# A change to a kernel

A Trainium2 kernel in raw Bass. Each change is traced through the code before it is run; then its result is given, and at the end why.

## The inputs

From the reference program:

~~~python
kernel_name = 'mk_adj_resnorm_d1_adj_r2_04b736'
_drawn_inputs = setup_inputs
def setup_inputs(seed: int=0):
    np.random.seed(seed)
    _w = jnp.asarray
    def _rec_inputs():
        import jax
        import jax.numpy as jnp
        _gk = jax.random.key(seed)
        x = 7.22e-05 + 1 * jax.random.normal(jax.random.fold_in(_gk, 1), (16, 512, 256), jnp.float32)
        _w = (1.0 + jnp.arange(512, dtype=jnp.float32)) ** (-0.5)
        _w = _w / _w.mean()
        _pij = jnp.clip(0.00390625 * _w[:, None] * _w[None, :], 0.0, 1.0)
        _a = jax.random.uniform(jax.random.fold_in(_gk, 2), (512, 512)) < _pij
        _a = jnp.logical_or(_a, jnp.swapaxes(_a, -1, -2))
        _a = jnp.logical_or(_a, jnp.eye(512, dtype=bool))
        _af = _a.astype(jnp.float32)
        _af = _af * jax.random.uniform(jax.random.fold_in(_gk, 3), (512, 512), jnp.float32, 0.05, 0.00390622)
        adj = _af
        return (x, adj)
    x, adj = _rec_inputs()
    def _L0_gnn_setup():
        import jax, jax.numpy as jnp
        import numpy as np
        B, N, D, T = (64, 128, 256, 3)
        def _lin(v, W, b):
            return jnp.einsum('...i,oi->...o', v, W) + b
        key = jax.random.key(seed)
        ks = jax.random.split(key, 12)
        s2 = 1.0 / np.sqrt(2 * D)
        s1 = 1.0 / np.sqrt(D)
        return {'x': jax.random.normal(ks[0], (B, N, D), jnp.float32), 'in_mat': jax.random.uniform(ks[1], (N, N), jnp.float32) / N, 'out_mat': jax.random.uniform(ks[2], (N, N), jnp.float32) / N, 'w3_w': jax.random.normal(ks[3], (D, 2 * D), jnp.float32) * s2, 'w3_b': jnp.zeros((D,), jnp.float32), 'u3_w': jax.random.normal(ks[4], (D, D), jnp.float32) * s1, 'u3_b': jnp.zeros((D,), jnp.float32), 'w4_w': jax.random.normal(ks[5], (D, 2 * D), jnp.float32) * s2, 'w4_b': jnp.zeros((D,), jnp.float32), 'w5_w': jax.random.normal(ks[6], (D, 2 * D), jnp.float32) * s2, 'w5_b': jnp.zeros((D,), jnp.float32), 'u5_w': jax.random.normal(ks[7], (D, D), jnp.float32) * s1, 'u5_b': jnp.zeros((D,), jnp.float32)}
    _L0_gnn_all = _L0_gnn_setup()
    _L0_gnn_in = {k: v for k, v in _L0_gnn_all.items() if k in ('w3_w', 'w3_b', 'u3_w', 'u3_b', 'w4_w', 'w4_b', 'w5_w', 'w5_b', 'u5_w', 'u5_b')}
    del _L0_gnn_all
    return {'x': x, 'adj': adj, 'L0_gnn_w3_w': _L0_gnn_in['w3_w'], 'L0_gnn_w3_b': _L0_gnn_in['w3_b'], 'L0_gnn_u3_w': _L0_gnn_in['u3_w'], 'L0_gnn_u3_b': _L0_gnn_in['u3_b'], 'L0_gnn_w4_w': _L0_gnn_in['w4_w'], 'L0_gnn_w4_b': _L0_gnn_in['w4_b'], 'L0_gnn_w5_w': _L0_gnn_in['w5_w'], 'L0_gnn_w5_b': _L0_gnn_in['w5_b'], 'L0_gnn_u5_w': _L0_gnn_in['u5_w'], 'L0_gnn_u5_b': _L0_gnn_in['u5_b']}
def setup_inputs(seed=0):
    import zlib
    import numpy as np
    out = dict(_drawn_inputs(seed))
    spreads = {'L0_gnn_w3_b': (0.0, 0.462),
     'L0_gnn_u3_b': (0.0, 0.409),
     'L0_gnn_w4_b': (0.0, 0.8),
     'L0_gnn_w5_b': (0.0, 0.1),
     'L0_gnn_u5_b': (0.0, 0.1)}
    factors = {'L0_gnn_w3_w': 3.969, 'L0_gnn_w4_w': 8.0}
    for name, (base, spread) in spreads.items():
        noise = np.random.default_rng([zlib.crc32(name.encode()), seed]).standard_normal(out[name].shape)
        drawn = base * np.exp(spread * noise) if base else spread * noise
        out[name] = jnp.asarray(drawn.astype(out[name].dtype))
    for name, factor in factors.items():
        out[name] = (out[name] * factor).astype(out[name].dtype)
    return out
~~~

## The kernel

This version passes the check below.

~~~python
from contextlib import ExitStack
import concourse.bass as bass
from concourse import mybir
def gated_graph_steps_kernel(nc: bass.Bass, x, adj, w3_w, w3_b, u3_w, u3_b, w4_w, w4_b,
                             w5_w, w5_b, u5_w, u5_b, out):
    F32 = mybir.dt.float32
    F32R = mybir.dt.float32r
    ALU = mybir.AluOpType
    ACT = mybir.ActivationFunctionType
    P = 128
    B, N, D = x.shape
    STEPS = 3
    SLOTS = 2
    PAIRS = B // SLOTS
    UNITS = STEPS * SLOTS
    NT = N // P
    DT = D // P
    HALVES = 2
    EPS = 1e-5
    LAST_STEP = UNITS - SLOTS
    QUAD = 32
    QUADS = P // QUAD
    MOVES = QUADS
    assert NT == QUADS and DT == HALVES and N == 512 and PAIRS >= 3
    def half(p, k, j):
        return 2 * UNITS * p + (2 * k + j + 1)
    def part(p, s, j):
        return 2 * SLOTS * p + (2 * s + j + 1)
    def once(p, s):
        return SLOTS * p + (s + 1)
    def summed(p, s, t):
        return SLOTS * NT * (p + 1) + (NT * s + t + 1)
    def stored(p):
        return 16 * (p + 1)
    def moved(p, k):
        return 16 * MOVES * STEPS * p + 16 * MOVES * (k // SLOTS + 1)
    def x_moved(p):
        return 16 * MOVES * (p + 1)
    ctx = ExitStack()
    with ctx:
        def sb(name, shape, dt=F32):
            return ctx.enter_context(nc.sbuf_tensor(name, shape, dt))
        def sem(name):
            return ctx.enter_context(nc.semaphore(name))
        adjT_hi = sb("adjT_hi", [P, NT, N], F32R)
        adjT_lo = sb("adjT_lo", [P, NT, N], F32R)
        WEIGHTS = ("u3", "w4", "w3", "w5", "u5")
        wT_hi = {w: sb(f"{w}T_hi", [P, DT, D], F32R) for w in WEIGHTS}
        wT_lo = {w: sb(f"{w}T_lo", [P, DT, D], F32R) for w in WEIGHTS}
        BIASES = ("w3", "w4", "w5", "u3", "u5")
        bias_in = sb("bias_in", [P, len(BIASES), DT])
        bias = sb("bias", [P, 3, DT])
        ident = sb("ident", [P, P])
        minus_half = sb("minus_half", [P, NT])
        table_scratch = sb("table_scratch", [P, 1])
        x_in = [sb(f"x_in{s}", [P, NT, D]) for s in range(SLOTS)]
        x_mixed = [sb(f"x_mixed{s}", [P, NT, D]) for s in range(SLOTS)]
        x_res = [sb(f"x_res{s}", [P, NT, D]) for s in range(SLOTS)]
        x_blocks = [sb(f"x_blocks{s}", [P, NT * D]) for s in range(SLOTS)]
        h_blocks = [sb(f"h_blocks{s}", [P, NT * D]) for s in range(SLOTS)]
        nat = [sb(f"nat{s}", [P, NT * D]) for s in range(SLOTS)]
        nat_hi = [sb(f"nat_hi{s}", [P, NT * D], F32R) for s in range(SLOTS)]
        nat_lo = [sb(f"nat_lo{s}", [P, NT * D], F32R) for s in range(SLOTS)]
        hT = [sb(f"hT{s}", [P, DT, N]) for s in range(SLOTS)]
        hT_hi = [sb(f"hT_hi{s}", [P, DT, N], F32R) for s in range(SLOTS)]
        hT_lo = [sb(f"hT_lo{s}", [P, DT, N], F32R) for s in range(SLOTS)]
        y = [sb(f"y{s}", [P, NT, D]) for s in range(SLOTS)]
        stats = [sb(f"stats{s}", [P, NT, 6]) for s in range(SLOTS)]
        moments = [sb(f"moments{s}", [P, NT, 2]) for s in range(SLOTS)]
        var_eps = [sb(f"var_eps{s}", [P, NT]) for s in range(SLOTS)]
        rstd = [sb(f"rstd{s}", [P, NT]) for s in range(SLOTS)]
        aT_hi = sb("aT_hi", [P, DT, N], F32R)
        aT_lo = sb("aT_lo", [P, DT, N], F32R)
        u_sb = sb("u_sb", [P, DT, N])
        r_sb = sb("r_sb", [P, DT, N])
        z_sb = sb("z_sb", [P, DT, N])
        v_sb = sb("v_sb", [P, DT, N])
        rh = sb("rh", [P, DT, N])
        rh_hi = sb("rh_hi", [P, DT, N], F32R)
        rh_lo = sb("rh_lo", [P, DT, N], F32R)
        change = sb("change", [P, DT, N])
        adj_in = sb("adj_in", [P, NT, N])
        w_in = {"w3": v_sb, "w4": r_sb, "w5": z_sb,
                "u3": change[:, 0, :].rearrange("p (t d) -> p t d", t=DT),
                "u5": change[:, 1, :].rearrange("p (t d) -> p t d", t=DT)}
        w_sum = {"w4": rh[:, 0, :].rearrange("p (t d) -> p t d", t=DT),
                 "w3": rh[:, 1, :].rearrange("p (t d) -> p t d", t=DT),
                 "w5": u_sb[:, 0, :].rearrange("p (t d) -> p t d", t=DT)}
        w_nat = {**w_sum, "u3": w_in["u3"], "u5": w_in["u5"]}
        banks = [ctx.enter_context(nc.psum_tensor(f"bank{i}", [P, N], F32)) for i in range(8)]
        u_bank, ra_bank, z_bank, v_bank = banks[0:2], banks[2:4], banks[4:6], banks[6:8]
        PREP = [("adj", 0, 4), ("adj", 1, 5), ("adj", 2, 6), ("adj", 3, 7),
                ("u3", 0, 4), ("w4", 0, 5), ("w3", 0, 6), ("w5", 0, 7), ("u5", 0, 0)]
        x_loaded = [sem(f"x_loaded{s}") for s in range(SLOTS)]
        x_mixed_loaded = [sem(f"x_mixed_loaded{s}") for s in range(SLOTS)]
        x_kept = [sem(f"x_kept{s}") for s in range(SLOTS)]
        hT_moved = [sem(f"hT_moved{s}") for s in range(SLOTS)]
        nat_moved = [sem(f"nat_moved{s}") for s in range(SLOTS)]
        y_stored = [sem(f"y_stored{s}") for s in range(SLOTS)]
        adj_loaded = sem("adj_loaded")
        w_loaded = {w: sem(f"{w}_loaded") for w in WEIGHTS}
        bias_loaded = sem("bias_loaded")
        prep_done = sem("prep_done")
        u_done = sem("u_done")
        r_done = sem("r_done")
        z_done = sem("z_done")
        v_done = sem("v_done")
        a_done = sem("a_done")
        prep_hi = sem("prep_hi")
        u_copied = sem("u_copied")
        r_ready = sem("r_ready")
        z_ready = sem("z_ready")
        v_ready = sem("v_ready")
        rh_hi_ready = sem("rh_hi_ready")
        h_hi_ready = sem("h_hi_ready")
        nat_hi_ready = sem("nat_hi_ready")
        a_hi_ready = sem("a_hi_ready")
        w_added = sem("w_added")
        prep_lo = sem("prep_lo")
        bias_ready = sem("bias_ready")
        r_summed = sem("r_summed")
        z_summed = sem("z_summed")
        rh_ready = sem("rh_ready")
        rh_lo_ready = sem("rh_lo_ready")
        diff_ready = sem("diff_ready")
        change_ready = sem("change_ready")
        h_ready = sem("h_ready")
        h_blocks_ready = sem("h_blocks_ready")
        x_blocks_ready = sem("x_blocks_ready")
        h_lo_ready = sem("h_lo_ready")
        nat_lo_ready = sem("nat_lo_ready")
        a_lo_ready = sem("a_lo_ready")
        y_summed = sem("y_summed")
        moments_ready = sem("moments_ready")
        var_ready = sem("var_ready")
        y_ready = sem("y_ready")
        scratch_ready = sem("scratch_ready")
        ident_zero = sem("ident_zero")
        ident_ready = sem("ident_ready")
        exponent_ready = sem("exponent_ready")
        rstd_ready = sem("rstd_ready")
        x_rows = x.rearrange("b (t p) d -> b p t d", p=P)
        x_mixed_rows = x.rearrange("b (p t) d -> b p t d", p=P)
        out_rows = out.rearrange("b (t p) d -> b p t d", p=P)
        HALF = NT * D // HALVES
        def flat_half(t, j):
            return t[:, j * HALF:(j + 1) * HALF]
        def by_quads(t, j):
            return t[:, :].rearrange("p (c a i) -> p a c i", a=QUADS, i=QUAD)[:, 2 * j:2 * j + 2]
        def nat_half(t, j):
            return t[:, :].rearrange("p (a c i) -> p a c i", a=QUADS, i=QUAD)[:, 2 * j:2 * j + 2]
        def flat(t):
            return t[:, :, :].rearrange("p t d -> p (t d)")
        block = ctx.enter_context(nc.Block())
        @block.sync
        def _(sp):
            def move_h(p, k):
                s = k % SLOTS
                sp.wait_ge(h_blocks_ready, half(p, k, 1))
                for a in range(QUADS):
                    sp.dma_start(nat[s][:, a * D:(a + 1) * D],
                                 h_blocks[s][a * QUAD:(a + 1) * QUAD, :].rearrange("j (b x) -> j b x", b=QUADS)
                                 ).then_inc(nat_moved[s], 16)
            def move_x(p, s):
                sp.wait_ge(x_blocks_ready, part(p, s, 1))
                for q in range(QUADS):
                    sp.dma_start(hT[s][:, :, q * P:(q + 1) * P],
                                 x_blocks[s][q * QUAD:(q + 1) * QUAD, :].rearrange("i (a d n) -> i a d n",
                                                                                  a=QUADS, d=DT)
                                 ).then_inc(hT_moved[s], 16)
            def load_x(b, s):
                sp.dma_start(x_in[s][:, :, :], x_rows[b]).then_inc(x_loaded[s], 16)
                sp.dma_start(x_mixed[s][:, :, :], x_mixed_rows[b]).then_inc(x_mixed_loaded[s], 16)
            load_x(0, 0)
            sp.dma_start(adj_in[:, :, :], adj.rearrange("(t p) m -> p t m", p=P)).then_inc(adj_loaded, 16)
            load_x(1, 1)
            for w, src in (("w3", w3_w), ("w5", w5_w)):
                sp.dma_start(w_in[w][:, :, :], src.rearrange("(t p) i -> p t i", p=P)).then_inc(w_loaded[w], 16)
            for s in range(SLOTS):
                move_x(0, s)
            def pair(p, last):
                sp.wait_ge(y_summed, summed(p - 1, 1, NT - 1))
                for s in range(SLOTS):
                    sp.dma_start(x_res[s][:, :, :], x_in[s][:, :, :]).then_inc(x_kept[s], 16)
                if not last:
                    sp.wait_ge(x_kept[0], 16 * p + 16)
                    sp.wait_ge(x_kept[1], 16 * p + 16)
                    sp.wait_ge(nat_lo_ready, half(p, 1, 1))
                    sp.wait_ge(x_blocks_ready, part(p, 1, 1))
                    for s in range(SLOTS):
                        load_x(SLOTS * p + (SLOTS + s), s)
                for k in range(UNITS):
                    move_h(p, k)
                    if k >= LAST_STEP and not last:
                        move_x(p + 1, k % SLOTS)
                for s in range(SLOTS):
                    sp.wait_ge(y_ready, once(p, s))
                    sp.dma_start(out_rows[SLOTS * p + s], y[s][:, :, :]).then_inc(y_stored[s], 16)
            with sp.Fori(0, PAIRS - 1) as p:
                pair(p, False)
            pair(PAIRS - 1, True)
            for s in range(SLOTS):
                sp.wait_ge(y_stored[s], stored(PAIRS))
        @block.gpsimd
        def _(pool):
            nc.gpsimd.memset(table_scratch[:, :], 0.0).then_inc(scratch_ready, 1)
            pool.sem_inc(y_summed, SLOTS * NT)
            for s in range(SLOTS):
                pool.sem_inc(y_stored[s], 16)
            nc.gpsimd.memset(ident[:, :], 0.0).then_inc(ident_zero, 1)
            pool.wait_ge(ident_zero, 1)
            nc.gpsimd.affine_select(out=ident[:, :], in_=ident[:, :], compare_op=ALU.not_equal, fill=1.0, base=0,
                                    pattern=[[-1, P]], channel_multiplier=1).then_inc(ident_ready, 1)
            for i, src in enumerate((w3_b, w4_b, w5_b, u3_b, u5_b)):
                pool.dma_start(bias_in[:, i, :], src.rearrange("(t p) -> p t", p=P),
                               allow_slow_non_contiguous=True).then_inc(bias_loaded, 16)
            nc.gpsimd.memset(minus_half[:, :], -0.5).then_inc(exponent_ready, 1)
            pool.wait_ge(exponent_ready, 1)
            def pair(p):
                for s in range(SLOTS):
                    pool.wait_ge(var_ready, once(p, s))
                    nc.gpsimd.tensor_tensor(rstd[s][:, :], var_eps[s][:, :], minus_half[:, :],
                                            ALU.pow).then_inc(rstd_ready, 1)
            with pool.Fori(0, PAIRS) as p:
                pair(p)
        @block.tensor
        def _(pe):
            def product(bank, w_hi, w_lo, m_hi, m_lo, first, last):
                nc.tensor.matmul(bank[:, :], w_hi, m_hi, start=first, stop=False)
                nc.tensor.matmul(bank[:, :], w_hi, m_lo, start=False, stop=False)
                return nc.tensor.matmul(bank[:, :], w_lo, m_hi, start=False, stop=last)
            def weigh(bank, w, j, m_hi, m_lo, first=True, last=True):
                for d in range(DT):
                    cols = slice(j * P, (j + 1) * P)
                    done = product(bank, wT_hi[w][:, d, cols], wT_lo[w][:, d, cols], m_hi[:, d, :], m_lo[:, d, :],
                                   first and d == 0, last and d == DT - 1)
                return done
            def adjacency(p, k, j, first=False):
                s = k % SLOTS
                if not first:
                    pe.wait_ge(r_ready, half(p, k - 1, j))
                for t in range(NT):
                    if j == 0 and t == 0:
                        pe.wait_ge(nat_lo_ready, half(p, k, 1))
                    if j == 0 and first:
                        pe.wait_ge(prep_lo, t + 1)
                    hi, lo = (n[s][:, t * D + j * P:t * D + (j + 1) * P] for n in (nat_hi, nat_lo))
                    done = product(ra_bank[j], hi, lo, adjT_hi[:, t, :], adjT_lo[:, t, :], t == 0, t == NT - 1)
                done.then_inc(a_done, 1)
            def prepare(q):
                what, i, bank = PREP[q]
                if what == "adj":
                    tiles = [adj_in[:, t, i * P:(i + 1) * P] for t in range(NT)]
                else:
                    tiles = [w_nat[what][:, t, d * P:(d + 1) * P] for d in range(DT) for t in range(DT)]
                for n, tile in enumerate(tiles):
                    done = nc.tensor.transpose(banks[bank][:, n * P:(n + 1) * P], tile, ident[:, :])
                done.then_inc(prep_done, 1)
            pe.wait_ge(ident_ready, 1)
            pe.wait_ge(adj_loaded, 16)
            for q in range(4):
                prepare(q)
            adjacency(0, 0, 0, first=True)
            for q in range(4, len(PREP)):
                if PREP[q][0] in w_sum:
                    pe.wait_ge(w_added, 1 + list(w_sum).index(PREP[q][0]))
                else:
                    pe.wait_ge(w_loaded[PREP[q][0]], 16)
                prepare(q)
            adjacency(0, 0, 1, first=True)
            pe.wait_ge(prep_lo, len(PREP))
            def pair(p, last):
                for k in range(UNITS):
                    s = k % SLOTS
                    pe.wait_ge(h_lo_ready, half(p, k, 1))
                    for j in range(HALVES):
                        weigh(u_bank[j], "u3", j, hT_hi[s], hT_lo[s]).then_inc(u_done, 1)
                    pe.wait_ge(a_lo_ready, half(p, k, 1))
                    for j in range(HALVES):
                        weigh(ra_bank[j], "w4", j, aT_hi, aT_lo).then_inc(r_done, 1)
                    if k > 0:
                        pe.wait_ge(z_ready, half(p, k - 1, 1))
                    for j in range(HALVES):
                        weigh(z_bank[j], "w3", j, aT_hi, aT_lo).then_inc(z_done, 1)
                    if k > 0:
                        pe.wait_ge(v_ready, half(p, k - 1, 1))
                    for j in range(HALVES):
                        weigh(v_bank[j], "w5", j, aT_hi, aT_lo, last=False)
                    pe.wait_ge(rh_lo_ready, half(p, k, 1))
                    for j in range(HALVES):
                        weigh(v_bank[j], "u5", j, rh_hi, rh_lo, first=False).then_inc(v_done, 1)
                    if k < UNITS - 1 or not last:
                        for j in range(HALVES):
                            adjacency(p, k + 1, j)
                if not last:
                    pe.wait_ge(z_ready, half(p, UNITS - 1, 1))
                    pe.wait_ge(v_ready, half(p, UNITS - 1, 1))
            with pe.Fori(0, PAIRS - 1) as p:
                pair(p, False)
            pair(PAIRS - 1, True)
        @block.scalar
        def _(act):
            for w, src in (("u3", u3_w), ("w4", w4_w), ("u5", u5_w)):
                act.dma_start(w_in[w][:, :, :], src.rearrange("(t p) i -> p t i", p=P)).then_inc(w_loaded[w], 16)
            def state_hi(p, k, s, j):
                nc.scalar.copy(hT_hi[s][:, j, :], hT[s][:, j, :]).then_inc(h_hi_ready, 1)
            def x_state_hi(p, s):
                act.wait_ge(hT_moved[s], x_moved(p))
                for j in range(HALVES):
                    state_hi(p, s, s, j)
            def new_rows(p, s):
                act.wait_ge(x_loaded[s], 16 * p + 16)
                for j in range(HALVES):
                    nc.scalar.copy(flat_half(nat_hi[s], j), flat_half(flat(x_in[s]), j)).then_inc(nat_hi_ready, 1)
            def a_high(p, k, j):
                act.wait_ge(a_done, half(p, k, j))
                nc.scalar.copy(aT_hi[:, j, :], ra_bank[j][:, :]).then_inc(a_hi_ready, 1)
            def load_table():
                nc.scalar.activation(table_scratch[:, :], table_scratch[:, :], ACT.Sigmoid)
            act.wait_ge(scratch_ready, 1)
            load_table()
            new_rows(0, 0)
            for q, (what, i, bank) in enumerate(PREP):
                if q == 4:
                    x_state_hi(0, 0)
                    a_high(0, 0, 0)
                act.wait_ge(prep_done, q + 1)
                dst = adjT_hi[:, i, :] if what == "adj" else flat(wT_hi[what])
                nc.scalar.copy(dst, banks[bank][:, :]).then_inc(prep_hi, 1)
            a_high(0, 0, 1)
            new_rows(0, 1)
            act.wait_ge(bias_ready, 3)
            act.wait_ge(prep_lo, len(PREP))
            def pair(p, last):
                def candidate(k):
                    for j in range(HALVES):
                        act.wait_ge(v_done, half(p, k, j))
                        nc.scalar.activation(v_sb[:, j, :], v_bank[j][:, :], ACT.Tanh,
                                             bias=bias[:, 2, j:j + 1]).then_inc(v_ready, 1)
                for k in range(UNITS):
                    s = k % SLOTS
                    for j in range(HALVES):
                        act.wait_ge(u_done, half(p, k, j))
                        nc.scalar.copy(u_sb[:, j, :], u_bank[j][:, :]).then_inc(u_copied, 1)
                    if 0 < k <= LAST_STEP:
                        for j in range(HALVES):
                            act.wait_ge(h_ready, half(p, k - 1, j))
                            state_hi(p, k + 1, 1 - s, j)
                    for j in range(HALVES):
                        act.wait_ge(r_summed, half(p, k, j))
                        nc.scalar.activation(r_sb[:, j, :], ra_bank[j][:, :], ACT.Sigmoid,
                                             bias=bias[:, 1, j:j + 1]).then_inc(r_ready, 1)
                    for j in range(HALVES):
                        act.wait_ge(rh_ready, half(p, k, j))
                        nc.scalar.copy(rh_hi[:, j, :], rh[:, j, :]).then_inc(rh_hi_ready, 1)
                    for j in range(HALVES):
                        act.wait_ge(z_summed, half(p, k, j))
                        nc.scalar.activation(z_sb[:, j, :], z_bank[j][:, :], ACT.Sigmoid,
                                             bias=bias[:, 0, j:j + 1]).then_inc(z_ready, 1)
                    if 0 < k <= LAST_STEP:
                        act.wait_ge(nat_moved[1 - s], moved(p, k - 1))
                        for j in range(HALVES):
                            nc.scalar.copy(by_quads(nat_hi[1 - s], j),
                                           nat_half(nat[1 - s], j)).then_inc(nat_hi_ready, 1)
                    if k == 0:
                        x_state_hi(p, 1)
                    if k >= LAST_STEP and not last:
                        new_rows(p + 1, k % SLOTS)
                    if k == UNITS - 1 and not last:
                        x_state_hi(p + 1, 0)
                    candidate(k)
                    if k < UNITS - 1 or not last:
                        for j in range(HALVES):
                            a_high(p, k + 1, j)
            with act.Fori(0, PAIRS - 1) as p:
                load_table()
                pair(p, False)
            pair(PAIRS - 1, True)
        @block.vector
        def _(dve):
            def new_rows_low(p, s):
                for j in range(HALVES):
                    dve.wait_ge(nat_hi_ready, half(p, s, j))
                    nc.vector.tensor_tensor(flat_half(nat_lo[s], j), flat_half(flat(x_in[s]), j),
                                            flat_half(nat_hi[s], j), ALU.subtract).then_inc(nat_lo_ready, 1)
            def transpose_x(p, s):
                dve.wait_ge(x_mixed_loaded[s], 16 * p + 16)
                for d in range(DT):
                    nc.vector.transpose(
                        x_blocks[s][:, :].rearrange("p (a d r t) -> p d a t r", a=QUADS, d=DT, t=NT)[:, d],
                        x_mixed[s][:, :, :].rearrange("p t (d i a) -> p d a t i", d=DT, a=QUADS)[:, d],
                    ).then_inc(x_blocks_ready, 1)
            def state_low(p, k, s):
                for j in range(HALVES):
                    dve.wait_ge(h_hi_ready, half(p, k, j))
                    nc.vector.tensor_tensor(hT_lo[s][:, j, :], hT[s][:, j, :], hT_hi[s][:, j, :],
                                            ALU.subtract).then_inc(h_lo_ready, 1)
            def a_low(p, k, j):
                dve.wait_ge(a_hi_ready, half(p, k, j))
                nc.vector.tensor_tensor(aT_lo[:, j, :], ra_bank[j][:, :], aT_hi[:, j, :],
                                        ALU.subtract).then_inc(a_lo_ready, 1)
            def prepare_low(q):
                what, i, bank = PREP[q]
                hi, lo = (adjT_hi[:, i, :], adjT_lo[:, i, :]) if what == "adj" else \
                    (flat(wT_hi[what]), flat(wT_lo[what]))
                dve.wait_ge(prep_hi, q + 1)
                nc.vector.tensor_tensor(lo, banks[bank][:, :], hi, ALU.subtract).then_inc(prep_lo, 1)
            transpose_x(0, 0)
            new_rows_low(0, 0)
            for q in range(4):
                prepare_low(q)
            for w, total in w_sum.items():
                dve.wait_ge(w_loaded[w], 16)
                nc.vector.tensor_tensor(total, w_in[w][:, :, 0:D], w_in[w][:, :, D:2 * D],
                                        ALU.add).then_inc(w_added, 1)
            transpose_x(0, 1)
            dve.wait_ge(bias_loaded, 16 * len(BIASES))
            for i, (a, b) in enumerate((("w3", "u3"), ("w4", "u3"), ("w5", "u5"))):
                nc.vector.tensor_tensor(bias[:, i, :], bias_in[:, BIASES.index(a), :],
                                        bias_in[:, BIASES.index(b), :], ALU.add).then_inc(bias_ready, 1)
            a_low(0, 0, 0)
            for q in range(4, len(PREP)):
                prepare_low(q)
            state_low(0, 0, 0)
            a_low(0, 0, 1)
            new_rows_low(0, 1)
            def pair(p, first, last):
                def update(k):
                    s = k % SLOTS
                    def diff(j):
                        dve.wait_ge(v_ready, half(p, k, j))
                        nc.vector.tensor_tensor(change[:, j, :], v_sb[:, j, :], hT[s][:, j, :],
                                                ALU.subtract).then_inc(diff_ready, 1)
                    def gate(j):
                        dve.wait_ge(diff_ready, half(p, k, j))
                        dve.wait_ge(z_ready, half(p, k, j))
                        nc.vector.tensor_tensor(change[:, j, :], z_sb[:, j, :], change[:, j, :],
                                                ALU.mult).then_inc(change_ready, 1)
                    def add(j):
                        dve.wait_ge(change_ready, half(p, k, j))
                        nc.vector.tensor_tensor(hT[s][:, j, :], hT[s][:, j, :], change[:, j, :],
                                                ALU.add).then_inc(h_ready, 1)
                    def blocks(j):
                        dve.wait_ge(h_ready, half(p, k, j))
                        nc.vector.transpose(
                            h_blocks[s][:, :].rearrange("p (b t d i) -> p d b t i", b=QUADS, t=NT, d=DT)[:, j],
                            hT[s][:, j, :].rearrange("p (t j b) -> p b t j", t=NT, b=QUADS),
                        ).then_inc(h_blocks_ready, 1)
                    diff(0)
                    gate(0)
                    diff(1)
                    add(0)
                    gate(1)
                    blocks(0)
                    add(1)
                    blocks(1)
                def residual(p, s):
                    dve.wait_ge(y_stored[s], stored(p))
                    dve.wait_ge(x_kept[s], 16 * p + 16)
                    dve.wait_ge(nat_moved[s], moved(p, LAST_STEP + s))
                    h_rows = nat[s][:, :].rearrange("p (a t d i) -> p t d a i", a=QUADS, t=NT, d=DT)
                    for t in range(NT):
                        x_row, y_row = (n[s][:, t, :].rearrange("p (d a i) -> p d a i", d=DT, a=QUADS)
                                        for n in (x_res, y))
                        nc.vector.tensor_tensor(y_row, h_rows[:, t], x_row, ALU.add).then_inc(y_summed, 1)
                def statistics(p, s):
                    for t in range(NT):
                        dve.wait_ge(y_summed, summed(p, s, t))
                        nc.vector.bn_stats(stats[s][:, t, :], y[s][:, t, :])
                    dve.drain()
                    for t in range(NT):
                        done = nc.vector.bn_aggr(moments[s][:, t, :], stats[s][:, t, :])
                    done.then_inc(moments_ready, 1)
                    dve.wait_ge(moments_ready, once(p, s))
                    nc.vector.tensor_scalar(var_eps[s][:, :], moments[s][:, :, 1], EPS, None,
                                            ALU.add).then_inc(var_ready, 1)
                def normalise(p, s):
                    dve.wait_ge(rstd_ready, once(p, s))
                    for t in range(NT):
                        done = nc.vector.tensor_scalar(y[s][:, t, :], y[s][:, t, :], moments[s][:, t, 0:1],
                                                       rstd[s][:, t:t + 1], ALU.subtract, ALU.mult)
                    done.then_inc(y_ready, 1)
                for k in range(UNITS):
                    s = k % SLOTS
                    if k == UNITS - 1:
                        finish = (p, 0)
                    elif k == 0 and not first:
                        finish = (p - 1, 1)
                    else:
                        finish = None
                    for j in range(HALVES):
                        dve.wait_ge(r_done, half(p, k, j))
                        dve.wait_ge(u_copied, half(p, k, j))
                        nc.vector.tensor_tensor(ra_bank[j][:, :], ra_bank[j][:, :], u_sb[:, j, :],
                                                ALU.add).then_inc(r_summed, 1)
                    for j in range(HALVES):
                        dve.wait_ge(r_ready, half(p, k, j))
                        nc.vector.tensor_tensor(rh[:, j, :], r_sb[:, j, :], hT[s][:, j, :],
                                                ALU.mult).then_inc(rh_ready, 1)
                    for j in range(HALVES):
                        dve.wait_ge(rh_hi_ready, half(p, k, j))
                        nc.vector.tensor_tensor(rh_lo[:, j, :], rh[:, j, :], rh_hi[:, j, :],
                                                ALU.subtract).then_inc(rh_lo_ready, 1)
                    for j in range(HALVES):
                        dve.wait_ge(z_done, half(p, k, j))
                        nc.vector.tensor_tensor(z_bank[j][:, :], z_bank[j][:, :], u_sb[:, j, :],
                                                ALU.add).then_inc(z_summed, 1)
                    if 0 < k <= LAST_STEP:
                        state_low(p, k + 1, 1 - s)
                        for j in range(HALVES):
                            dve.wait_ge(nat_hi_ready, half(p, k + 1, j))
                            nc.vector.tensor_tensor(by_quads(nat_lo[1 - s], j), nat_half(nat[1 - s], j),
                                                    by_quads(nat_hi[1 - s], j),
                                                    ALU.subtract).then_inc(nat_lo_ready, 1)
                    if finish:
                        residual(*finish)
                        statistics(*finish)
                    if k == 0:
                        state_low(p, 1, 1)
                    if k in (2, 3) and not last:
                        transpose_x(p + 1, k - 2)
                    if k >= LAST_STEP and not last:
                        new_rows_low(p + 1, k % SLOTS)
                    if k == UNITS - 1 and not last:
                        state_low(p, UNITS, 0)
                    if finish:
                        normalise(*finish)
                    update(k)
                    if k < UNITS - 1 or not last:
                        for j in range(HALVES):
                            a_low(p, k + 1, j)
                if last:
                    residual(p, 1)
                    statistics(p, 1)
                    normalise(p, 1)
            pair(0, True, False)
            with dve.Fori(1, PAIRS - 1) as p:
                pair(p, False, False)
            pair(PAIRS - 1, False, True)
_INS = ['x', 'adj', 'L0_gnn_w3_w', 'L0_gnn_w3_b', 'L0_gnn_u3_w', 'L0_gnn_u3_b', 'L0_gnn_w4_w', 'L0_gnn_w4_b',
        'L0_gnn_w5_w', 'L0_gnn_w5_b', 'L0_gnn_u5_w', 'L0_gnn_u5_b']
_OUTS = [((16, 512, 256), 'float32')]
def kernel(**inputs):
    import numpy as _np
    import concourse.bacc as _bacc
    from concourse import mybir as _mybir
    from concourse.bass_utils import run_bass_kernel_spmd as _run
    nc = _bacc.Bacc("TRN2", target_bir_lowering=False, num_devices=1)
    arrays, args = {}, []
    for name in _INS:
        a = _np.ascontiguousarray(inputs[name])
        arrays[f"in_{name}_dram"] = a
        args.append(nc.dram_tensor(f"in_{name}_dram", a.shape, _mybir.dt.from_np(a.dtype), kind="ExternalInput").ap())
    for i, (shape, dtype) in enumerate(_OUTS):
        dt = _mybir.dt.from_np(_np.dtype(dtype))
        args.append(nc.dram_tensor(f"out_{i}_dram", shape, dt, kind="ExternalOutput").ap())
    gated_graph_steps_kernel(nc, *args)
    r = _run(nc, [arrays], core_ids=[0])
    return r.results[0]["out_0_dram"]
~~~

## The check

Each version is built for the chip and then run in the instruction-level simulator with its race detector on. The run must end, and the outputs must be finite and agree with the reference within bounds. A version can fail by a data race, a semaphore race, a deadlock, NaN or inf, wrong values, a read of memory that it has not written, or a refusal by the build. The simulator fills memory that was never written with NaN and refuses most reads of bytes that still belong to an earlier tile. The race detector takes semaphore waits and drains, with what follows from them, as order. Queue order serves between TensorE's matmuls and transposes, except in the row-tile case below; on another engine it does not order a compute instruction's write after an earlier compute instruction's read, whatever the distance. It also counts as data races, when nothing orders them, two engines on one PSUM bank and 32-partition quadrant, reads included; two matmuls from different row tiles of one tiling mode into one bank and quadrant; and two Pool instructions in which different Q7 cores both read or both write the same 16 partitions, the cores being counted from each operand's start partition. A wait on an engine's compute instruction covers its earlier compute instructions. Most reads of SBUF or PSUM bytes last written under another tensor's name are refused, padding included.

## Change 1, to the kernel above

~~~diff
--- before.py
+++ after.py
@@ -29,7 +29,7 @@
     def once(p, s):
         return SLOTS * p + (s + 1)
     def summed(p, s, t):
-        return SLOTS * NT * (p + 1) + (NT * s + t + 1)
+        return SLOTS * NT * p + (NT * s + t + 1)
     def stored(p):
         return 16 * (p + 1)
     def moved(p, k):
@@ -168,49 +168,59 @@
                                  x_blocks[s][q * QUAD:(q + 1) * QUAD, :].rearrange("i (a d n) -> i a d n",
                                                                                   a=QUADS, d=DT)
                                  ).then_inc(hT_moved[s], 16)
-            def load_x(b, s):
-                sp.dma_start(x_in[s][:, :, :], x_rows[b]).then_inc(x_loaded[s], 16)
-                sp.dma_start(x_mixed[s][:, :, :], x_mixed_rows[b]).then_inc(x_mixed_loaded[s], 16)
-            load_x(0, 0)
             sp.dma_start(adj_in[:, :, :], adj.rearrange("(t p) m -> p t m", p=P)).then_inc(adj_loaded, 16)
-            load_x(1, 1)
-            for w, src in (("w3", w3_w), ("w5", w5_w)):
-                sp.dma_start(w_in[w][:, :, :], src.rearrange("(t p) i -> p t i", p=P)).then_inc(w_loaded[w], 16)
-            for s in range(SLOTS):
-                move_x(0, s)
-            def pair(p, last):
-                sp.wait_ge(y_summed, summed(p - 1, 1, NT - 1))
-                for s in range(SLOTS):
-                    sp.dma_start(x_res[s][:, :, :], x_in[s][:, :, :]).then_inc(x_kept[s], 16)
-                if not last:
-                    sp.wait_ge(x_kept[0], 16 * p + 16)
-                    sp.wait_ge(x_kept[1], 16 * p + 16)
-                    sp.wait_ge(nat_lo_ready, half(p, 1, 1))
-                    sp.wait_ge(x_blocks_ready, part(p, 1, 1))
-                    for s in range(SLOTS):
-                        load_x(SLOTS * p + (SLOTS + s), s)
+            sp.dma_start(x_in[0][:, :, :], x_rows[0]).then_inc(x_loaded[0], 16)
+            sp.dma_start(x_mixed[0][:, :, :], x_mixed_rows[0]).then_inc(x_mixed_loaded[0], 16)
+            move_x(0, 0)
+            sp.dma_start(x_mixed[1][:, :, :], x_mixed_rows[1]).then_inc(x_mixed_loaded[1], 16)
+            sp.dma_start(x_in[1][:, :, :], x_rows[1]).then_inc(x_loaded[1], 16)
+            move_x(0, 1)
+            def store(p, s):
+                sp.wait_ge(y_ready, once(p, s))
+                sp.dma_start(out_rows[SLOTS * p + s], y[s][:, :, :]).then_inc(y_stored[s], 16)
+            def pair(p, first, last):
                 for k in range(UNITS):
                     move_h(p, k)
+                    if k == 0:
+                        if not first:
+                            store(p - 1, 1)
+                        for s in range(SLOTS):
+                            sp.wait_ge(x_loaded[s], 16 * p + 16)
+                            sp.dma_start(x_res[s][:, :, :], x_in[s][:, :, :]).then_inc(x_kept[s], 16)
                     if k >= LAST_STEP and not last:
                         move_x(p + 1, k % SLOTS)
-                for s in range(SLOTS):
-                    sp.wait_ge(y_ready, once(p, s))
-                    sp.dma_start(out_rows[SLOTS * p + s], y[s][:, :, :]).then_inc(y_stored[s], 16)
-            with sp.Fori(0, PAIRS - 1) as p:
-                pair(p, False)
-            pair(PAIRS - 1, True)
+                    if k < LAST_STEP and not last:
+                        if k == 0:
+                            sp.wait_ge(nat_lo_ready, half(p, 1, 1))
+                            sp.wait_ge(x_blocks_ready, part(p, 1, 1))
+                            for s in range(SLOTS):
+                                sp.wait_ge(x_kept[s], 16 * p + 16)
+                        s = k % SLOTS
+                        row = SLOTS * p + (SLOTS + s)
+                        if k < SLOTS:
+                            sp.dma_start(x_mixed[s][:, :, :], x_mixed_rows[row]).then_inc(x_mixed_loaded[s], 16)
+                        else:
+                            sp.dma_start(x_in[s][:, :, :], x_rows[row]).then_inc(x_loaded[s], 16)
+                store(p, 0)
+            pair(0, True, False)
+            with sp.Fori(1, PAIRS - 1) as p:
+                pair(p, False, False)
+            pair(PAIRS - 1, False, True)
+            store(PAIRS - 1, 1)
             for s in range(SLOTS):
                 sp.wait_ge(y_stored[s], stored(PAIRS))
         @block.gpsimd
         def _(pool):
             nc.gpsimd.memset(table_scratch[:, :], 0.0).then_inc(scratch_ready, 1)
-            pool.sem_inc(y_summed, SLOTS * NT)
             for s in range(SLOTS):
                 pool.sem_inc(y_stored[s], 16)
             nc.gpsimd.memset(ident[:, :], 0.0).then_inc(ident_zero, 1)
             pool.wait_ge(ident_zero, 1)
             nc.gpsimd.affine_select(out=ident[:, :], in_=ident[:, :], compare_op=ALU.not_equal, fill=1.0, base=0,
                                     pattern=[[-1, P]], channel_multiplier=1).then_inc(ident_ready, 1)
+            pool.wait_ge(x_loaded[0], 16)
+            for w, src in (("u3", u3_w), ("w4", w4_w), ("w3", w3_w), ("w5", w5_w), ("u5", u5_w)):
+                pool.dma_start(w_in[w][:, :, :], src.rearrange("(t p) i -> p t i", p=P)).then_inc(w_loaded[w], 16)
             for i, src in enumerate((w3_b, w4_b, w5_b, u3_b, u5_b)):
                 pool.dma_start(bias_in[:, i, :], src.rearrange("(t p) -> p t", p=P),
                                allow_slow_non_contiguous=True).then_inc(bias_loaded, 16)
@@ -300,8 +310,6 @@
             pair(PAIRS - 1, True)
         @block.scalar
         def _(act):
-            for w, src in (("u3", u3_w), ("w4", w4_w), ("u5", u5_w)):
-                act.dma_start(w_in[w][:, :, :], src.rearrange("(t p) i -> p t i", p=P)).then_inc(w_loaded[w], 16)
             def state_hi(p, k, s, j):
                 nc.scalar.copy(hT_hi[s][:, j, :], hT[s][:, j, :]).then_inc(h_hi_ready, 1)
             def x_state_hi(p, s):
@@ -426,6 +434,7 @@
             new_rows_low(0, 1)
             def pair(p, first, last):
                 def update(k):
+                    more = k < UNITS - 1 or not last
                     s = k % SLOTS
                     def diff(j):
                         dve.wait_ge(v_ready, half(p, k, j))
@@ -451,8 +460,13 @@
                     diff(1)
                     add(0)
                     gate(1)
-                    blocks(0)
+                    if not more:
+                        blocks(0)
                     add(1)
+                    if more:
+                        a_low(p, k + 1, 0)
+                        blocks(0)
+                        a_low(p, k + 1, 1)
                     blocks(1)
                 def residual(p, s):
                     dve.wait_ge(y_stored[s], stored(p))
@@ -517,18 +531,15 @@
                         statistics(*finish)
                     if k == 0:
                         state_low(p, 1, 1)
-                    if k in (2, 3) and not last:
-                        transpose_x(p + 1, k - 2)
+                    if k in (3, 4) and not last:
+                        transpose_x(p + 1, k - 3)
                     if k >= LAST_STEP and not last:
                         new_rows_low(p + 1, k % SLOTS)
                     if k == UNITS - 1 and not last:
                         state_low(p, UNITS, 0)
+                    update(k)
                     if finish:
                         normalise(*finish)
-                    update(k)
-                    if k < UNITS - 1 or not last:
-                        for j in range(HALVES):
-                            a_low(p, k + 1, j)
                 if last:
                     residual(p, 1)
                     statistics(p, 1)
~~~

### Trace

1. Hunks in order.
- `summed` loses its offset of `SLOTS * NT`; touches `y_summed`.
- Sync prologue reordered; the `w3`/`w5` loads leave.
- Sync `pair` rewritten: `store`, `x_res` copies and next-pair loads move inside the `k` loop; the `y_summed` wait is dropped; pair 0 is peeled.
- Pool: the `y_summed` pre-increment goes; five weight DMAs are added behind `x_loaded[0]`.
- Scalar: three weight DMAs removed.
- Vector `update`: `a_low` moves between `add(1)` and `blocks(1)`.
- `transpose_x` moves to k=3,4; `normalise` moves after `update`.

2. `y_summed`. With no pre-increment, residual(0,0) raises it to 1..4 and `summed(0,0,t)` = t+1. residual(0,1) gives 5..8, matching `summed(0,1,t)` = 5+t. The last pair has `summed(7,1,3)` = 56+8 = 64, the total. `statistics` is the only waiter left, so the counts agree.

3. Prologue. `move_x(0, 0)` waits `x_blocks_ready` ≥ 2, which needs only `x_mixed[0]`, issued just above it. `move_x(0, 1)` waits for 4, from `transpose_x(0, 1)`. That sits behind `prepare_low(0..3)` and the `w_added` sums. These need `adj_loaded`, `x_loaded[0]` (through `new_rows(0, 0)`), `ident_ready` and the Pool weight loads, none of which is issued behind `move_x(0, 1)`. No cycle forms.

4. Pool weight DMAs. They are fp32 to fp32 into SBUF, issued from GpSimd, each on its own `w_loaded[w]` with 16. The destinations `v_sb`, `r_sb`, `z_sb` and the two halves of `change` have no earlier writer and are disjoint from `ident` and `table_scratch`. Readers still wait on `w_loaded`. Pool waits `x_loaded[0]` ≥ 16. Could the second load of `x_in[0]` be unordered with that wait? It follows move_h(0,2), which follows the TensorE work, the weights and hence Pool's wait.

5. Overwrite of `x_res` without the `y_summed` wait. Pair p's copies are issued after move_h(p,0), which waits `h_blocks_ready` ≥ half(p,0,1) = 12p+2, raised by `blocks(1)` of update(p,0). On VectorE, residual(p-1,0) runs at k=5 of pair p-1, and residual(p-1,1) runs at k=0 of pair p before `update(k)`. A wait on an engine's compute instruction covers its earlier compute instructions, so both reads precede the copies. `store(p - 1, 1)` also waits `y_ready` ≥ 2p, later still. The source is guarded by the new `sp.wait_ge(x_loaded[s], 16 * p + 16)`.

6. Reloads for pair p+1. `x_mixed[0]` loads at k=0, `x_mixed[1]` at k=1, `x_in[0]` at k=2, `x_in[1]` at k=3, with row = 2p+2+s: rows 2,3 for p=0 and 14,15 for p=6.
- All four follow the k=0 waits.
- `nat_lo_ready` ≥ 12p+4 covers `new_rows_low(p, 1)` and, through `nat_hi_ready`, the ScalarE reads of `x_in`.
- `x_blocks_ready` ≥ 4p+4 covers the transposes reading `x_mixed`.
- `x_kept[s]` ≥ 16p+16 covers the copy reading `x_in`.
- Each load semaphore has one DMA in flight, since the previous load's consumers were awaited first.

7. Do those k=0 waits block? 12p+4 is raised at k=5 of pair p-1 (prologue for p=0), and 4p+4 at k=4 of pair p-1. Both are already met.

8. `transpose_x` at k=3,4. At k=3 it needs `x_mixed_loaded[0]` = 16p+32, issued after move_h(p,0); at k=4 slot 1, issued after move_h(p,1). Both depend only on earlier work.
- `move_x(p + 1, 0)` at sync k=4 waits part(p+1,0,1) = 4p+6, raised at vector k=3. `move_x(p + 1, 1)` at k=5 waits 4p+8, raised at vector k=4.
- The transpose overwrites `x_blocks[s]`, last read by move_x(p,s). VectorE saw that finish through `state_low`, whose `h_hi_ready` wait follows ScalarE's `hT_moved` wait: slot 0 at k=5 of the previous pair, slot 1 at k=0.
- `new_rows(p + 1, s)` at k=4,5 needs the `x_in` loads of sync k=2,3, which are behind move_h(p,3) at the latest and so available.

9. Stores. `y_ready` order: normalise(p,0) at k=5 gives 2p+1, normalise(p,1) at the next k=0 gives 2p+2.
- `store(p, 0)` follows move_h(p,5) and move_x(p+1,1). normalise(p,0) comes after update(5), which holds a_low(p,6,j). That needs `adjacency(p, 6, j)`, `r_ready` of unit 5 and `new_rows_low(p + 1, 0)` from k=4, none behind the store.
- `store(p - 1, 1)` follows move_h(p,0); normalise(p-1,1) needs `rstd_ready`, from `statistics` earlier in the same k.
- residual(p,0) waits `y_stored[0]` ≥ 16(p+1), meaning store(p-1,0), issued at the end of the previous sync pair. residual(p,1) needs store(p-1,1), issued at k=0 of pair p.
- Final totals are 16 + 8·16 = 144 = `stored(8)`, with `store(7, 1)` after `y_ready` = 16.

10. Deadlock through `a_low` before `blocks`? blocks(k) now waits for a_low(k+1,0), hence adjacency(k+1), which waits `nat_lo_ready` ≥ half(p,k+1,1). That comes from VectorE's subtract at unit k before `update`, fed by move_h(k-1), the other slot. It does not need blocks(k). For k=0 it comes from `new_rows_low(p, 1)`. In the last unit of pair 7 `more` is false and the old order holds. Each `blocks` runs once either way, in order 0 then 1.

11. Neighbours of the moved instructions.
- `blocks(j)` still waits `h_ready` ≥ half(p,k,j).
- `a_low` reads `ra_bank[j]` after `a_hi_ready`, so after ScalarE's read. The next TensorE write of that bank waits `a_lo_ready` ≥ half(p,k+1,1).
- Its write of `aT_lo` must follow the `w5` matmuls of unit k: `diff(j)` waits `v_ready`, which follows `v_done`.
- `blocks` overwrites `h_blocks[s]`, read by move_h(k-2). For k=2..5 that finished before the `nat_lo` subtract of unit k-1 (through `nat_moved`). For k=0,1 `residual` waited on `nat_moved[s]`.

12. Does `blocks` reading `hT[s]` later meet a write? move_x(p+1,s) follows move_h(p,4+s), which waits for `blocks(1)`. The update two units on writes `hT[s]` after waits chained through move_h, as in step 11. move_h(p,0) writes `nat[0]` after residual(p-1,0), and move_h(p,1) writes `nat[1]` after residual(p-1,1), both covered by `h_blocks_ready`.

13. `normalise` after `update`. It writes `y[s]` after the `bn_stats` reads. The `drain` and the `rstd_ready` chain order those. It reads `moments[s]` and `rstd[s]`, whose next writers come a pair later, behind `y_stored[s]`, which follows `y_ready`. In pair 7, normalise(7,0) directly precedes residual(7,1), which touches slot 1 only.

14. Same-engine write after read on `aT_lo` or `change`? `aT_lo` is read only by TensorE. `diff(0)` of the next unit writes `change[:, 0]` after `add(0)` read it, and VectorE's own `h_ready` wait in `blocks(0)` still lies between them.

15. Weighing. Counts agree, no wait cycle appears, and no buffer or operand type is new. The riskiest new access is the `x_res` overwrite that lost its `y_summed` wait. `sp.wait_ge(h_blocks_ready, half(p, k, 1))` in move_h(p,0) closes it, since both residual reads precede that increment on VectorE. The version is expected to pass.

Verdict before the run: it passes the check (chance of passing: 85 in 100).

### Result

The version passed the check.

## Why change 1 passed

A near version failed with a data race:

~~~text
RaceCondition: Single-core race (core 0)
READ(x_in1) without proper synchronization with prior op WRITE(x_in1) that updates x_loaded1 to 16, but this READ only waited on x_loaded1 >= 0. Both are SDMA packets (numbered per (queue, engine) ring, over the whole run, in the order their producers registered them): prior is packets on HWDGE queue of SP (qSPDynamicHW) engines 0,1,2,3,4,5,6,7,8,9,10,11,12,13,14,15 (#8 on engine 0); current is packets on HWDGE queue of SP (qSPDynamicHW) engines 0,1,2,3,4,5,6,7,8,9,10,11,12,13,14,15 (#14 on engine 0): same ring (engine 0), but no packet from #8 up to (not including) #14 carries DMB, and a bit  [cut]
[cut]
~~~

From that version to this one (the hunks that bear on the fault; 2 others are left out):

~~~diff
--- before.py
+++ after.py
@@ -176,18 +176,24 @@
             sp.dma_start(x_in[1][:, :, :], x_rows[1]).then_inc(x_loaded[1], 16)
             move_x(0, 1)
-            def pair(p, last):
-                sp.wait_ge(y_summed, summed(p - 1, 1, NT - 1))
-                for s in range(SLOTS):
-                    sp.dma_start(x_res[s][:, :, :], x_in[s][:, :, :]).then_inc(x_kept[s], 16)
-                if not last:
-                    sp.wait_ge(x_kept[0], 16 * p + 16)
-                    sp.wait_ge(x_kept[1], 16 * p + 16)
-                    sp.wait_ge(nat_lo_ready, half(p, 1, 1))
-                    sp.wait_ge(x_blocks_ready, part(p, 1, 1))
+            def store(p, s):
+                sp.wait_ge(y_ready, once(p, s))
+                sp.dma_start(out_rows[SLOTS * p + s], y[s][:, :, :]).then_inc(y_stored[s], 16)
+            def pair(p, first, last):
                 for k in range(UNITS):
                     move_h(p, k)
+                    if k == 0:
+                        if not first:
+                            store(p - 1, 1)
+                        for s in range(SLOTS):
+                            sp.wait_ge(x_loaded[s], 16 * p + 16)
+                            sp.dma_start(x_res[s][:, :, :], x_in[s][:, :, :]).then_inc(x_kept[s], 16)
                     if k >= LAST_STEP and not last:
                         move_x(p + 1, k % SLOTS)
                     if k < LAST_STEP and not last:
+                        if k == 0:
+                            sp.wait_ge(nat_lo_ready, half(p, 1, 1))
+                            sp.wait_ge(x_blocks_ready, part(p, 1, 1))
+                            for s in range(SLOTS):
+                                sp.wait_ge(x_kept[s], 16 * p + 16)
                         s = k % SLOTS
                         row = SLOTS * p + (SLOTS + s)
@@ -207,5 +213,4 @@
         def _(pool):
             nc.gpsimd.memset(table_scratch[:, :], 0.0).then_inc(scratch_ready, 1)
-            pool.sem_inc(y_summed, SLOTS * NT)
             for s in range(SLOTS):
                 pool.sem_inc(y_stored[s], 16)
~~~

The exposed place is the copy `sp.dma_start(x_res[s][:, :, :], x_in[s][:, :, :])`, a DMA that reads what an earlier DMA loaded. The Trainium skill, "DMA: Bandwidth & Descriptors", gives the rule: a shared queue does not order two DMAs, so the issuer must wait on the first one's semaphore. The message agrees.

In the near version the copy opened `pair`. Its `y_summed` wait was met in pair 0 by `pool.sem_inc(y_summed, SLOTS * NT)`. `move_x(0, 1)` waits for `transpose_x(0, 1)`, which follows `new_rows_low(0, 0)` on VectorE and so covers `x_loaded[0]`, but precedes `new_rows_low(0, 1)`. Nothing covered slot 1, hence "only waited on x_loaded1 >= 0". The READ of `x_in1` is this copy at `s` = 1, the only DMA in the printed code that reads that buffer.

The first kernel had the same unguarded copy, but `load_x` issued `x_in[1]` before `x_mixed[1]`. The later load's semaphore write lands after earlier writes of its DMA engine, by the same page, which likely protected it. Change 1 reverses that order.

This version adds `sp.wait_ge(x_loaded[s], 16 * p + 16)` directly before the copy. The copy also follows `move_h(p, 0)`, whose `h_blocks_ready` wait (2 in pair 0) comes after `new_rows_low(0, 1)` and hence after ScalarE's `x_loaded[1]` wait. Either guard alone: not run. The pass is the simulator's.

On a chip. No chip run of this version is shown, and a pass in the simulator leaves that open.

The trace in hindsight. The forecast was right. Step 5 decided it: it closed the `x_res` overwrite through `h_blocks_ready` ≥ 12p+2 and named the new `x_loaded[s]` wait, a guard the near version lacked. Step 15 ranked the overwrite as riskiest; the near version failed on the read of `x_in[1]`.

Step 10 is false for k=5 in "That comes from VectorE's subtract at unit k before `update`, fed by move_h(k-1)": that subtract runs only for k=1..4, and half(p,6,1) = 12p+14 is raised by `new_rows_low(p + 1, 0)` at unit 4, as step 9 had it. No cycle follows from the correction. Step 1 is imprecise on `store`: only `store(p - 1, 1)` sits inside the `k` loop, while `store(p, 0)` comes after it, as step 9 had it. No step rested on left-out lines. The result settles the cycle questions of steps 3, 9 and 10 in the simulator.

To carry over. When loads on one DMA queue are reordered, or a DMA that reads a loaded buffer is moved, check for each slot on the first trip that the issuing engine waits, directly or through a chain of waits, for that load's own semaphore to reach its full count.
